# A change to a kernel

A Trainium2 kernel in Tile for eight cores. Each change is traced through the code before it is run; then its result is given, and at the end why.

## The reference

~~~python
import numpy as np
import jax
import jax.numpy as jnp
def _softmax(x, axis=-1):
    return jax.nn.softmax(x, axis=axis)
def _gelu(x):
    return jax.nn.gelu(x, approximate=True)
def _silu(x):
    return jax.nn.silu(x)
def _sigmoid(x):
    return jax.nn.sigmoid(x)
def _layernorm(x, axis=-1, eps=1e-05):
    m = jnp.mean(x, axis=axis, keepdims=True)
    v = jnp.var(x, axis=axis, keepdims=True)
    return (x - m) / jnp.sqrt(v + eps)
def _scatter_add(tgt, idx, src, axis=0):
    return tgt.at[idx].add(src)
def _segment_sum(src, seg, n):
    return jax.ops.segment_sum(src, seg, n)
kernel_name = 'mk_seq_preln_d1_jaxref_r8_f909ba'
def setup_float32(seed: int=0):
    np.random.seed(seed)
    _w = jnp.asarray
    def _L0_attn_setup():
        import jax, jax.numpy as jnp
        import numpy as np
        D_MODEL = 128
        N_HEADS = 16
        D_K = D_MODEL // N_HEADS
        B, S = (4, 256)
        key = jax.random.key(0)
        ks = jax.random.split(key, 9)
        sc = 1.0 / np.sqrt(D_MODEL)
        return {'x': jax.random.normal(ks[0], (B, S, D_MODEL), dtype=jnp.float32), 'Wq': jax.random.normal(ks[1], (D_MODEL, D_MODEL), dtype=jnp.float32) * sc, 'bq': jax.random.normal(ks[2], (D_MODEL,), dtype=jnp.float32) * 0.02, 'Wk': jax.random.normal(ks[3], (D_MODEL, D_MODEL), dtype=jnp.float32) * sc, 'bk': jax.random.normal(ks[4], (D_MODEL,), dtype=jnp.float32) * 0.02, 'Wv': jax.random.normal(ks[5], (D_MODEL, D_MODEL), dtype=jnp.float32) * sc, 'bv': jax.random.normal(ks[6], (D_MODEL,), dtype=jnp.float32) * 0.02, 'Wo': jax.random.normal(ks[7], (D_MODEL, D_MODEL), dtype=jnp.float32) * sc, 'bo': jax.random.normal(ks[8], (D_MODEL,), dtype=jnp.float32) * 0.02}
    _L0_attn_in = _L0_attn_setup()
    def _L0_ffn_setup():
        import jax, jax.numpy as jnp
        import numpy as np
        B, S, D, F, E = (8, 128, 128, 512, 8)
        EPS = 1e-05
        key = jax.random.key(0)
        ks = jax.random.split(key, 4)
        s = 0.02
        return {'input_features': jax.random.normal(ks[0], (B, S, D), jnp.float32), 'centroids': jax.random.normal(ks[1], (E, D), jnp.float32) * 0.1, 'ln_g': jnp.ones((E, D), jnp.float32), 'ln_b': jnp.zeros((E, D), jnp.float32), 'w1': jax.random.normal(ks[2], (E, D, F), jnp.float32) * s, 'b1': jnp.zeros((E, F), jnp.float32), 'w2': jax.random.normal(ks[3], (E, F, D), jnp.float32) * s, 'b2': jnp.zeros((E, D), jnp.float32)}
    _L0_ffn_in = _L0_ffn_setup()
    _d = {'L0_attn_x': _L0_attn_in['x'], 'L0_attn_Wq': _L0_attn_in['Wq'], 'L0_attn_bq': _L0_attn_in['bq'], 'L0_attn_Wk': _L0_attn_in['Wk'], 'L0_attn_bk': _L0_attn_in['bk'], 'L0_attn_Wv': _L0_attn_in['Wv'], 'L0_attn_bv': _L0_attn_in['bv'], 'L0_attn_Wo': _L0_attn_in['Wo'], 'L0_attn_bo': _L0_attn_in['bo'], 'L0_ffn_centroids': _L0_ffn_in['centroids'], 'L0_ffn_ln_g': _L0_ffn_in['ln_g'], 'L0_ffn_ln_b': _L0_ffn_in['ln_b'], 'L0_ffn_w1': _L0_ffn_in['w1'], 'L0_ffn_b1': _L0_ffn_in['b1'], 'L0_ffn_w2': _L0_ffn_in['w2'], 'L0_ffn_b2': _L0_ffn_in['b2']}
    _x0 = _d['L0_attn_x']
    _d['L0_attn_x'] = jax.random.normal(jax.random.fold_in(jax.random.key(0), 1), (4, 1024, 128), dtype=_x0.dtype)
    del _x0
    return _d
def reference_float32(L0_attn_x, L0_attn_Wq, L0_attn_bq, L0_attn_Wk, L0_attn_bk, L0_attn_Wv, L0_attn_bv, L0_attn_Wo, L0_attn_bo, L0_ffn_centroids, L0_ffn_ln_g, L0_ffn_ln_b, L0_ffn_w1, L0_ffn_b1, L0_ffn_w2, L0_ffn_b2):
    def _L0_attn_ref(x, Wq, bq, Wk, bk, Wv, bv, Wo, bo):
        import jax, jax.numpy as jnp
        import numpy as np
        D_MODEL = 128
        N_HEADS = 16
        D_K = D_MODEL // N_HEADS
        B, S = (4, 256)
        b, s, _ = x.shape
        q = (x @ Wq + bq).reshape(b, s, N_HEADS, D_K).transpose(0, 2, 1, 3)
        k = (x @ Wk + bk).reshape(b, s, N_HEADS, D_K).transpose(0, 2, 1, 3)
        v = (x @ Wv + bv).reshape(b, s, N_HEADS, D_K).transpose(0, 2, 1, 3)
        scores = jnp.einsum('bhqd,bhkd->bhqk', q, k) / jnp.sqrt(jnp.float32(D_K))
        attn = jax.nn.softmax(scores, axis=-1)
        out = jnp.einsum('bhqk,bhkd->bhqd', attn, v)
        out = out.transpose(0, 2, 1, 3).reshape(b, s, D_MODEL)
        return out @ Wo + bo
    def _L0_ffn_ref(input_features, centroids, ln_g, ln_b, w1, b1, w2, b2):
        import jax, jax.numpy as jnp
        import numpy as np
        B, S, D, F, E = (8, 128, 128, 512, 8)
        EPS = 1e-05
        x = input_features.reshape(-1, D)
        aff = jax.lax.stop_gradient(x @ centroids.T)
        eid = jnp.argmax(aff, axis=-1)
        alpha = jax.nn.sigmoid(jnp.sum(x * centroids[eid], axis=-1, keepdims=True))
        mu = jnp.mean(x, axis=-1, keepdims=True)
        var = jnp.mean((x - mu) ** 2, axis=-1, keepdims=True)
        xn = (x - mu) * jax.lax.rsqrt(var + EPS)
        xln = xn * ln_g[eid] + ln_b[eid]
        onehot = jax.nn.one_hot(eid, E, dtype=x.dtype)
        ffn = jnp.zeros_like(x)
        for e in range(E):
            h = jax.nn.relu(xln @ w1[e] + b1[e])
            ffn = ffn + onehot[:, e:e + 1] * (h @ w2[e] + b2[e])
        out = x + alpha * ffn
        return out.reshape(input_features.shape)
    x = L0_attn_x
    x = x + _L0_attn_ref(_layernorm(x, axis=-1), L0_attn_Wq, L0_attn_bq, L0_attn_Wk, L0_attn_bk, L0_attn_Wv, L0_attn_bv, L0_attn_Wo, L0_attn_bo)
    x = x + _L0_ffn_ref(_layernorm(x, axis=-1), L0_ffn_centroids, L0_ffn_ln_g, L0_ffn_ln_b, L0_ffn_w1, L0_ffn_b1, L0_ffn_w2, L0_ffn_b2)
    return x
_drawn_inputs = setup_float32
def setup_float32(seed=0):
    import zlib
    import numpy as np
    out = dict(_drawn_inputs(seed))
    spreads = {'L0_ffn_ln_g': (1.0, 0.6),
     'L0_ffn_ln_b': (0.0, 2.0),
     'L0_ffn_b1': (0.0, 0.638),
     'L0_ffn_b2': (0.0, 0.1)}
    factors = {'L0_attn_bq': 21.886, 'L0_attn_bk': 64.0}
    for name, (base, spread) in spreads.items():
        noise = np.random.default_rng([zlib.crc32(name.encode()), seed]).standard_normal(out[name].shape)
        drawn = base * np.exp(spread * noise) if base else spread * noise
        out[name] = jnp.asarray(drawn.astype(out[name].dtype))
    for name, factor in factors.items():
        out[name] = (out[name] * factor).astype(out[name].dtype)
    return out
def setup_inputs():
    return {k: jnp.asarray(v).astype(jnp.bfloat16) for k, v in setup_float32(0).items()}
def reference(**inputs):
    out = reference_float32(**{k: v.astype(jnp.float32) for k, v in inputs.items()})
    return jax.tree.map(lambda v: v.astype(jnp.bfloat16), out)
~~~

## The kernel

This version passes the check below.

~~~python
import math
from concourse import mybir
import concourse.bass as bass
from concourse.masks import make_identity
F32 = mybir.dt.float32
BF = mybir.dt.bfloat16
AF = mybir.ActivationFunctionType
OP = mybir.AluOpType
ET = mybir.EngineType
EPS = 1e-5
NE = 8
ONES2 = 1.0019378662109375
def input_shard_spec():
    return {"L0_attn_x": (("core_a", "core_b"), None, None)}
def kernel(tc, ins, outs):
    nc = tc.nc
    out = outs[0]
    x_in = ins["L0_attn_x"]
    with (
        tc.sbuf_pool(name="cst", bufs=1) as cst,
        tc.sbuf_pool(name="pp", bufs=14) as pp,
        tc.sbuf_pool(name="wk", bufs=2) as wk,
        tc.psum_pool(name="sc", bufs=3) as scp,
        tc.psum_pool(name="ms", bufs=2) as msp,
    ):
        C = lambda shape, dt, name: cst.tile(shape, dt, name=name)
        xt = C([128, 2, 2, 2, 128], BF, "xt")
        xtf = xt[:].rearrange("p a h i d -> p (a h i) d")
        xq = C([128, 2, 2, 128], BF, "xq")
        wraw = {n: C([128, 128], BF, "raw" + n) for n in ("Wq", "Wk", "Wv")}
        brow = C([1, 2, 16, 32], BF, "brow")
        bvb = C([128, 16, 8], BF, "bvb")
        wqp = C([128, 16, 32], BF, "wqp")
        wkp = C([128, 16, 32], BF, "wkp")
        epst = C([128, 1], F32, "epst")
        mhalf = C([128, 4], F32, "mhalf")
        one1 = C([1, 128], BF, "one1")
        ident = C([128, 128], BF, "ident")
        vaug = C([128, 8, 16, 32], BF, "vaug")
        wop = C([128, 4, 128], BF, "wop")
        gbc = C([128, 128], BF, "gbc")
        b1r = C([8, 512], BF, "b1r")
        w1 = C([128, NE, 512], BF, "w1")
        w2 = C([128, 4, NE, 128], BF, "w2")
        b2bc = C([128, NE, 128], BF, "b2bc")
        iota8 = C([128, 8], F32, "iota8")
        identf = C([128, 128], F32, "identf")
        ident3 = C([128, 128], BF, "ident3")
        lastr = C([128, 1], F32, "lastr")
        selc = C([8, 8, 128], BF, "selc")
        mln = C([128, NE, 128], BF, "mln")
        w1p = C([128, NE, 512], BF, "w1p")
        gT = C([128, 72], F32, "gT")
        gTb = C([128, 8], BF, "gTb")
        xT = C([128, 1024], BF, "xT")
        QT = C([128, 4, 512], BF, "QT")
        KT = C([128, 4, 1024], BF, "KT")
        bcol = C([128, 8], F32, "bcol")
        xnb = [C([128, 128], BF, f"xnb{i}") for i in range(2)]
        xbt = C([128, 128], BF, "xbt")
        st = C([128, 8, 6], F32, "st")
        mv = C([128, 8, 2], F32, "mv")
        rstd = C([128, 8], F32, "rstd")
        nmr = C([128, 8], F32, "nmr")
        xh = C([128, 8, 128], BF, "xh")
        with tc.manual_schedule():
            half_pe = nc.tensor.partition_id() % 2
            half_pool = nc.gpsimd.partition_id() % 2
            xv = x_in[0].rearrange("(h p a i) d -> a p h (i d)", h=2, a=2, i=2)
            for a in range(2):
                nc.sync.dma_start(out=xt[:, a].rearrange("p h i d -> p h (i d)"), in_=xv[a])
            for n in ("Wk", "Wq"):
                nc.scalar.dma_start(out=wraw[n][:], in_=ins["L0_attn_" + n][:, :])
            nc.scalar.preload_act_table_set("natural_log_exp_and_others")
            nc.gpsimd.memset(brow[:], 0.0)
            nc.gpsimd.memset(brow[:, 1, :, 8:9], 1.0)
            nc.sync.dma_start(out=brow[:, 1, :, 0:8], in_=ins["L0_attn_bk"][:].rearrange("(o h d) -> o h d", o=1, d=8))
            nc.sync.dma_start(out=brow[:, 0, :, 0:8], in_=ins["L0_attn_bq"][:].rearrange("(o h d) -> o h d", o=1, d=8))
            nc.sync.dma_start(out=wraw["Wv"][:], in_=ins["L0_attn_Wv"][:, :])
            nc.sync.dma_start(out=bvb[:].rearrange("p h d -> p (h d)"), in_=ins["L0_attn_bv"][:].partition_broadcast(128))
            make_identity(nc, ident[:])
            nc.gpsimd.memset(one1[:], 1.0)
            nc.gpsimd.memset(gbc[:], 0.0)
            nc.sync.dma_start(out=gbc[0:8, :], in_=ins["L0_ffn_ln_g"][:, :])
            nc.sync.dma_start(out=gbc[32:40, :], in_=ins["L0_ffn_ln_b"][:, :])
            nc.sync.dma_start(out=gbc[64:72, :], in_=ins["L0_ffn_centroids"][:, :])
            nc.sync.dma_start(out=b1r[:], in_=ins["L0_ffn_b1"][:, :])
            for e in range(0, NE, 2):
                nc.sync.dma_start(out=w1[:, e:e + 2, :], in_=ins["L0_ffn_w1"][e:e + 2, :, :].rearrange("e d f -> d e f"))
            nc.gpsimd.memset(wop[:], 0.0)
            for j in range(4):
                nc.sync.dma_start(
                    out=wop[32 * j:32 * j + 8, :, :],
                    in_=ins["L0_attn_Wo"][:, :].rearrange("(g j d) m -> j d g m", g=4, j=4)[j],
                )
            nc.sync.dma_start(out=wop[8:9, 0, :], in_=ins["L0_attn_bo"][:].rearrange("(o m) -> o m", o=1))
            nc.sync.dma_start(out=b2bc[:].rearrange("p e m -> p (e m)"), in_=ins["L0_ffn_b2"][:, :].rearrange("e m -> (e m)").partition_broadcast(128))
            for f in range(4):
                nc.sync.dma_start(out=w2[:, f], in_=ins["L0_ffn_w2"][:, f * 128:(f + 1) * 128, :].rearrange("e f m -> f e m"))
            nc.gpsimd.memset(vaug[:].bitcast(F32), ONES2)
            nc.gpsimd.memset(mhalf[:], -0.5)
            nc.gpsimd.tensor_copy(lastr[:], ident[:, 127:128])
            nc.gpsimd.tensor_scalar(ident3[:], ident[:], lastr[:], None, op0=OP.subtract)
            nc.gpsimd.memset(ident3[:, 127:128], 0.0)
            nc.gpsimd.memset(selc[:].bitcast(F32), 0.0)
            nc.gpsimd.tensor_copy(selc[:, :, 127:128].rearrange("k e o -> k (e o)"), ident[0:8, 0:8])
            nc.gpsimd.tensor_copy(identf[:], ident[:])
            nc.gpsimd.iota(iota8[:], pattern=[[1, 8]], base=0, channel_multiplier=0, allow_small_or_imprecise_dtypes=True)
            for i in range(2):
                nc.gpsimd.memset(xnb[i][:, 127:128], 1.0)
            nc.gpsimd.tensor_copy(xq[:], xt[:, :, bass.ds(half_pool, 1), :, :].rearrange("p a h i d -> p a (h i) d"))
            nc.vector.memset(epst[:], EPS)
            nc.vector.memset(wkp[:].bitcast(F32), 0.0)
            nc.vector.memset(wqp[:].bitcast(F32), 0.0)
            nc.vector.memset(xbt[:], 1.0)
            def prep_w(dst, n):
                nc.vector.tensor_copy(dst[:, :, 0:8], wraw[n][:].rearrange("p (h d) -> p h d", d=8))
            def stats(i):
                nc.vector.bn_stats(st[:, i, :], xtf[:, i, :])
            def aggr(i):
                nc.vector.bn_aggr(mv[:, i, :], st[:, i, :])
            def norm(i):
                nc.vector.tensor_scalar(xh[:, i, :], xtf[:, i, :], mv[:, i, 0:1], rstd[:, i:i + 1], op0=OP.subtract, op1=OP.mult)
            bp = msp.tile([128, 8], F32, tag="m", name="bp")
            for i in range(8):
                nc.tensor.matmul(bp[:, i:i + 1], brow[:].rearrange("o a h d -> o (a h d)")[:, i * 128:(i + 1) * 128], one1[:, 0:1], start=(i == 0), stop=True, skip_group_check=True)
            prep_w(wkp, "Wk")
            stats(0)
            stats(1)
            aggr(0)
            stats(2)
            aggr(1)
            stats(3)
            aggr(2)
            aggr(3)
            nc.scalar.activation(rstd[:, 0:4], mv[:, 0:4, 1], AF.Ln, bias=epst[:])
            nc.scalar.activation(rstd[:, 0:4], rstd[:, 0:4], AF.Exp, scale=-0.5)
            prep_w(wqp, "Wq")
            nc.vector.tensor_copy(bcol[:], bp[:])
            nc.vector.scalar_tensor_tensor(nmr[:, 2:4], mv[:, 2:4, 0], -1.0, rstd[:, 2:4], op0=OP.mult, op1=OP.mult)
            norm(0)
            norm(1)
            for i in (2, 3):
                nc.scalar.activation(xh[:, i, :], xtf[:, i, :], AF.Identity, scale=rstd[:, i:i + 1], bias=nmr[:, i:i + 1])
            tp = scp.tile([128, 512], BF, tag="s", name="tp")
            for i in range(4):
                nc.tensor.transpose(tp[:, i * 128:(i + 1) * 128], xh[:, i, :], ident[:])
            nc.vector.tensor_copy(xT[:, 0:256], tp[:, 0:256])
            nc.scalar.copy(xT[:, 256:512], tp[:, 256:512])
            wqf = wqp[:].rearrange("p h d -> p (h d)")
            wkf = wkp[:].rearrange("p h d -> p (h d)")
            xTv = xT[:].rearrange("p (a h n) -> p a h n", a=2, h=2)
            def bias_add(dst, src, b):
                nc.vector.tensor_scalar(dst, src, b, None, op0=OP.add)
            kps = scp.tile([128, 512], F32, tag="s", name="kps")
            nc.tensor.matmul(kps[:], wkf[:, 0:128], xT[:, 0:512], start=True, stop=True)
            qps = scp.tile([128, 256], F32, tag="s", name="qps")
            nc.tensor.matmul(qps[:], wqf[:, 0:128], xTv[:, 0, bass.ds(half_pe, 1), :], start=True, stop=True)
            bias_add(KT[:, 0, 0:256], kps[:, 0:256], bcol[:, 4:5])
            nc.scalar.activation(KT[:, 0, 256:512], kps[:, 256:512], AF.Identity, bias=bcol[:, 4:5])
            bias_add(QT[:, 0, 0:256], qps[:], bcol[:, 0:1])
        def proj_q(g, a):
            ps = msp.tile([128, 256], F32, tag="m", name="qps")
            nc.tensor.matmul(ps[:], wqf[:, g * 128:(g + 1) * 128], xTv[:, a, bass.ds(half_pe, 1), :], start=True, stop=True)
            bias_add(QT[:, g, a * 256:(a + 1) * 256], ps[:], bcol[:, g:g + 1])
        def proj_k(g, a):
            ps = msp.tile([128, 512], F32, tag="m", name="kps")
            nc.tensor.matmul(ps[:], wkf[:, g * 128:(g + 1) * 128], xT[:, a * 512:(a + 1) * 512], start=True, stop=True)
            bias_add(KT[:, g, a * 512:(a + 1) * 512], ps[:], bcol[:, 4 + g:5 + g])
        def ln_b():
            for i in range(4, 8):
                stats(i)
                aggr(i)
            nc.gpsimd.tensor_scalar(rstd[:, 4:8], mv[:, 4:8, 1], EPS, None, op0=OP.add)
            nc.gpsimd.tensor_tensor(rstd[:, 4:8], rstd[:, 4:8], mhalf[:], op=OP.pow)
        def ln_c():
            for i in range(4, 8):
                norm(i)
            tp = msp.tile([128, 512], BF, tag="m", name="tp")
            for i in range(4):
                nc.tensor.transpose(tp[:, i * 128:(i + 1) * 128], xh[:, 4 + i, :], ident[:])
            nc.vector.tensor_copy(xT[:, 512:1024], tp[:])
        def proj_v(a):
            ps = msp.tile([128, 4, 16, 8], F32, tag="m", name="vps")
            for i in range(4):
                nc.tensor.matmul(ps[:, i].rearrange("p h d -> p (h d)"), xT[:, (a * 4 + i) * 128:(a * 4 + i + 1) * 128], wraw["Wv"][:], start=True, stop=True)
            nc.vector.tensor_tensor(
                vaug[:, a * 4:a * 4 + 4, :, 0:8], ps[:],
                bvb[:].unsqueeze(1).to_broadcast([128, 4, 16, 8]), op=OP.add)
        sc_scale = 1.0 / math.sqrt(8.0)
        order = [(0, g, a) for a in range(2) for g in range(4)]
        order += [(t, g, a) for t in range(1, 4) for g in range(4) for a in range(2)]
        P = {}
        def scores(t, g, a):
            ss = [scp.tile([128, 2, 512], F32, tag="s", name="s") for _ in range(2)]
            for u in range(4):
                for j in range(4):
                    kt = a * 4 + u
                    nc.tensor.matmul(
                        ss[j // 2][:, j % 2, u * 128:(u + 1) * 128],
                        KT[32 * j:32 * j + 32, g, kt * 128:(kt + 1) * 128],
                        QT[32 * j:32 * j + 32, g, t * 128:(t + 1) * 128],
                        start=True, stop=True,
                    )
            ps = []
            for s in ss:
                p = pp.tile([128, 2, 512], BF, tag="p", name="p")
                nc.scalar.activation(p[:], s[:], AF.Exp, scale=sc_scale)
                ps.append(p)
            P[(t, g, a)] = ps
        obs = {}
        def pv(t, g):
            o = msp.tile([128, 128], F32, tag="m", name="o")
            for a in range(2):
                ps = P.pop((t, g, a))
                for u in range(4):
                    for j in range(4):
                        nc.tensor.matmul(
                            o[32 * j:32 * j + 32, :], vaug[:, a * 4 + u, 4 * g + j, :],
                            ps[j // 2][:, j % 2, u * 128:(u + 1) * 128],
                            start=(a == 0 and u == 0), stop=(a == 1 and u == 3),
                        )
            ot = wk.tile([128, 4, 32], F32, tag="ot", name="ot")
            nc.vector.transpose(ot[:].rearrange("p a d -> p (a d)"), o[:])
            rc = wk.tile([128, 4], F32, tag="rc", name="rc")
            nc.vector.reciprocal(rc[:], ot[:, :, 8])
            on = wk.tile([128, 4, 32], BF, tag="on", name="on")
            nc.vector.tensor_tensor(on[:], ot[:], rc[:].unsqueeze(2).to_broadcast([128, 4, 32]), op=OP.mult)
            ob = wk.tile([128, 128], BF, tag=f"ob{g}", name="ob")
            nc.vector.transpose(ob[:], on[:].rearrange("p a d -> p (a d)"))
            obs[(t, g)] = ob
        def setup_slices():
            def s_gbc():
                ps = msp.tile([128, 128], BF, tag="m", name="gps")
                nc.tensor.transpose(ps[:], gbc[:], ident[:])
                nc.vector.tensor_copy(gT[:], ps[:, 0:72])
                nc.vector.tensor_copy(gTb[:], ps[:, 0:8])
                nc.gpsimd.tensor_tensor(mln[:], ident3[:].unsqueeze(1).to_broadcast([128, NE, 128]), gTb[:].unsqueeze(2).to_broadcast([128, NE, 128]), op=OP.mult)
                nc.gpsimd.tensor_copy(mln[:, :, 127:128].rearrange("p e o -> p (e o)"), gT[:, 32:40])
            yield s_gbc
            for e in range(NE):
                def s_w(e=e):
                    ps = msp.tile([128, 512], F32, tag="m", name="w1ps")
                    nc.tensor.matmul(ps[:], mln[:, e, :], w1[:, e, :], start=True, stop=False)
                    nc.tensor.matmul(ps[:], selc[:, e, :], b1r[:], start=False, stop=True)
                    nc.vector.tensor_copy(w1p[:, e, :], ps[:])
                yield s_w
        every = [cst.tile([128, 8, 128], BF, name=f"every{t}") for t in range(4)]
        mine = [cst.tile([128, 128], BF, name=f"mine{t}") for t in range(4)]
        class Post:
            def __init__(self, t, cc, tail=False):
                self.t, self.cc, self.tail = t, cc, tail
            def ps(self, shape, dt, name):
                if self.tail:
                    return scp.tile(shape, dt, tag="s", name=name)
                return msp.tile(shape, dt, tag="m", name=name)
            def outp(self):
                t = self.t
                ps = self.ps([128, 128], F32, "ops")
                for g in range(4):
                    nc.tensor.matmul(ps[:], obs[(t, g)][:], wop[:, g, :], start=(g == 0), stop=(g == 3))
                x1 = wk.tile([128, 128], F32, tag="x1", name="x1")
                nc.vector.tensor_tensor(x1[:], ps[:], xq[:, t // 2, t % 2, :], op=OP.add)
                s6 = wk.tile([128, 6], F32, tag="s6", name="s6")
                nc.vector.bn_stats(s6[:], x1[:])
                m2 = wk.tile([128, 2], F32, tag="m2", name="m2")
                nc.vector.bn_aggr(m2[:], s6[:])
                ve = wk.tile([128, 2], F32, tag="ve", name="ve")
                nc.vector.tensor_scalar(ve[:, 0:1], m2[:, 1:2], EPS, None, op0=OP.add)
                nc.vector.tensor_scalar(ve[:, 1:2], m2[:, 1:2], 1.0 + EPS, EPS * EPS, op0=OP.mult, op1=OP.add)
                r2 = wk.tile([128, 2], F32, tag="r2", name="r2")
                if self.tail:
                    lv = wk.tile([128, 2], F32, tag="lv", name="lv")
                    nc.scalar.activation(lv[:], ve[:], AF.Ln)
                    nc.scalar.activation(r2[:], lv[:], AF.Exp, scale=-0.5)
                else:
                    nc.gpsimd.tensor_tensor(r2[:], ve[:], mhalf[:, 0:2], op=OP.pow)
                xn = wk.tile([128, 128], F32, tag="xn", name="xn")
                nc.vector.tensor_scalar(xn[:], x1[:], m2[:, 0:1], r2[:, 1:2], op0=OP.subtract, op1=OP.mult)
                xb = xnb[t % 2]
                if not self.tail:
                    nc.gpsimd.tensor_copy(xb[:, 0:127], xn[:, 0:127])
                rho = wk.tile([128, 1], F32, tag="rho", name="rho")
                nc.vector.scalar_tensor_tensor(rho[:], ve[:, 1:2], r2[:, 0:1], r2[:, 1:2], op0=OP.mult, op1=OP.mult)
                xs = wk.tile([128, 128], F32, tag="xs", name="xs")
                nc.gpsimd.tensor_scalar(xs[:], x1[:], m2[:, 0:1], r2[:, 0:1], op0=OP.subtract, op1=OP.mult)
                nc.gpsimd.tensor_add(xs[:], xs[:], x1[:])
                self.xn, self.xs, self.rho, self.xb = xn, xs, rho, xb
            def tr(self):
                ps = self.ps([128, 128], F32, "xnps")
                nc.tensor.transpose(ps[:], self.xn[:], identf[:])
                xnf = wk.tile([128, 128], F32, tag="xnf", name="xnf")
                nc.vector.tensor_copy(xnf[:], ps[:])
                self.xnf = xnf
                if self.tail:
                    nc.scalar.copy(xbt[0:127, :], ps[0:127, :])
            def route(self):
                t = self.t
                ps = self.ps([128, 8], F32, "afps")
                nc.tensor.matmul(ps[:], self.xnf[:], gT[:, 64:72], start=True, stop=True)
                af = wk.tile([128, 8], F32, tag="af", name="af")
                nc.vector.tensor_copy(af[:], ps[:])
                m8 = wk.tile([128, 8], F32, tag="m8", name="m8")
                i8 = wk.tile([128, 8], mybir.dt.uint32, tag="i8", name="i8")
                nc.vector.max_with_indices(out_max=m8[:], out_indices=i8[:], in_=af[:])
                i0 = wk.tile([128, 1], F32, tag="i0", name="i0")
                nc.vector.tensor_copy(i0[:], i8[:, 0:1])
                oh = wk.tile([128, 8], F32, tag="oh", name="oh")
                nc.vector.tensor_scalar(oh[:], iota8[:], i0[:], None, op0=OP.is_equal)
                if not self.tail:
                    ohb = wk.tile([128, 8], BF, tag="ohb", name="ohb")
                    nc.vector.tensor_copy(ohb[:], oh[:])
                    dm = wk.tile([128, NE, 128], BF, tag="dm", name="dm")
                    nc.vector.tensor_tensor(dm[:], ident[:].unsqueeze(1).to_broadcast([128, NE, 128]), ohb[:].unsqueeze(2).to_broadcast([128, NE, 128]), op=OP.mult)
                    self.dm = dm
                z = wk.tile([128, 1], F32, tag="z", name="z")
                nc.vector.tensor_scalar(z[:], m8[:, 0:1], self.rho[:], -80.0, op0=OP.mult, op1=OP.max)
                ez = wk.tile([128, 1], F32, tag="ez", name="ez")
                nc.scalar.activation(ez[:], z[:], AF.Exp, scale=-1.0)
                nc.vector.tensor_scalar(ez[:], ez[:], 1.0, None, op0=OP.add)
                nc.vector.reciprocal(ez[:], ez[:])
                am = wk.tile([128, 8], F32, tag="am", name="am")
                nc.vector.tensor_scalar(am[:], oh[:], ez[:], None, op0=OP.mult)
                self.am = am
                if self.tail:
                    return
                bt = wk.tile([128, NE, 128], F32, tag="bt", name="bt")
                nc.gpsimd.tensor_tensor(bt[:], b2bc[:], am[:].unsqueeze(2).to_broadcast([128, NE, 128]), op=OP.mult)
                nc.gpsimd.tensor_add(bt[:, 0:4, :], bt[:, 0:4, :], bt[:, 4:8, :])
                nc.gpsimd.tensor_add(bt[:, 0:2, :], bt[:, 0:2, :], bt[:, 2:4, :])
                nc.gpsimd.tensor_add(bt[:, 0, :], bt[:, 0, :], bt[:, 1, :])
                nc.gpsimd.tensor_add(self.xs[:], self.xs[:], bt[:, 0, :])
            def xm(self, q):
                if q == 0:
                    self.xmt = wk.tile([128, NE, 128], BF, tag="xm", name="xm")
                    self.ht = wk.tile([128, 4, 128], BF, tag="ht", name="ht")
                ps = self.ps([128, 4, 128], F32, "xmps")
                nc.tensor.matmul(ps[:], self.xb[:], self.dm[:, 4 * q:4 * q + 4, :], start=True, stop=True)
                nc.vector.tensor_copy(self.xmt[:, 4 * q:4 * q + 4, :], ps[:])
            def h(self, f):
                ps = self.ps([128, 128], F32, "hps")
                for e in range(NE):
                    nc.tensor.matmul(ps[:], w1p[:, e, f * 128:(f + 1) * 128], self.xmt[:, e, :], start=(e == 0), stop=(e == NE - 1))
                nc.vector.tensor_scalar(self.ht[:, f, :], ps[:], 0.0, None, op0=OP.max)
            def y(self, q):
                ps = self.ps([128, 2, 128], F32, "yps")
                for f in range(4):
                    nc.tensor.matmul(ps[:], self.ht[:, f, :], w2[:, f, 2 * q:2 * q + 2, :], start=(f == 0), stop=(f == 3))
                self.comb(ps, 2 * q)
            def comb(self, ps, e0):
                for i in range(2):
                    e = e0 + i
                    dst = mine[self.t] if e == NE - 1 else self.xs
                    nc.vector.scalar_tensor_tensor(dst[:], ps[:, i, :], self.am[:, e:e + 1], self.xs[:], op0=OP.mult, op1=OP.add)
                if e0 == NE - 2:
                    cc, t = self.cc, self.t
                    cc.remote_dma_broadcast_einops(every[t][:], mine[t][:], remote_sem=cc.sems[t], repeat="R p f -> S p R f")
                    cc.wait_inc(cc.sems[t], 16, acquire=[every[t][:]])
                    nc.sync.dma_start(out=oview[:, 0:4, t, :], in_=every[t][:, 0:4, :])
                    (nc.scalar if self.tail else nc.sync).dma_start(out=oview[:, 4:8, t, :], in_=every[t][:, 4:8, :])
            def dense(self):
                hts = []
                for e in range(NE):
                    ps = self.ps([128, 4, 128], F32, "hps")
                    for f in range(4):
                        nc.tensor.matmul(ps[:, f, :], w1p[:, e, f * 128:(f + 1) * 128], xbt[:], start=True, stop=True)
                    ht = wk.tile([128, 4, 128], BF, tag=f"hd{e}", name="hd")
                    if e % 2 == 0:
                        nc.scalar.activation(ht[:], ps[:], AF.Relu)
                    else:
                        nc.vector.tensor_scalar(ht[:], ps[:], 0.0, None, op0=OP.max)
                    hts.append(ht)
                for q in range(4):
                    ps = self.ps([128, 2, 128], F32, "yps")
                    nc.tensor.matmul(ps[:], one1[:], b2bc[0:1, 2 * q:2 * q + 2, :], start=True, stop=False, skip_group_check=True)
                    for i in range(2):
                        e = 2 * q + i
                        for f in range(4):
                            nc.tensor.matmul(ps[:, i, :], hts[e][:, f, :], w2[:, f, e, :], start=False, stop=(f == 3), skip_group_check=True)
                    self.comb(ps, 2 * q)
        oview = out[:, :, :].rearrange("b (h p t) d -> p (b h) t d", h=2, t=4)
        with tc.collective(replica_groups=[list(range(8))], shared_outs=[e[:] for e in every], sems=4) as cc:
            with tc.manual_schedule(engines={ET.PE, ET.Activation}):
                todo = {k: [] for k in range(0, 40)}
                def at(k, *fns):
                    todo[k].extend(fns)
                L = lambda f, *a: (lambda: f(*a))
                at(0, L(proj_k, 1, 0), L(proj_q, 1, 0), ln_b)
                at(1, L(proj_k, 2, 0), L(proj_q, 2, 0), ln_c)
                at(2, L(proj_k, 3, 0), L(proj_q, 3, 0), L(proj_k, 0, 1))
                at(3, L(proj_v, 0), L(proj_k, 1, 1))
                at(4, L(proj_k, 2, 1), L(proj_v, 1))
                at(5, L(proj_k, 3, 1), L(proj_q, 0, 1))
                at(6, L(proj_q, 1, 1))
                at(7, L(proj_q, 2, 1))
                at(8, L(proj_q, 3, 1))
                sl = list(setup_slices())
                at(6, sl[0])
                for e, k in enumerate([9, 10, 10, 11, 12, 12, 13, 14]):
                    at(k, sl[1 + e])
                for g in range(4):
                    todo[6 + g].insert(0, L(pv, 0, g))
                    for t in range(1, 4):
                        todo[8 * t + 2 * g + 3].insert(0, L(pv, t, g))
                posts = [Post(t, cc) for t in range(3)] + [Post(3, cc, True)]
                def place(p, b, plan):
                    for k, names in plan.items():
                        for nm in names.split():
                            f = getattr(p, nm.rstrip("0123456789"))
                            at(b + k, L(f, int(nm[-1])) if nm[-1].isdigit() else f)
                place(posts[0], 10, {0: "outp", 2: "tr", 3: "route", 5: "xm0", 6: "xm1", 7: "h0", 8: "h1 h2", 9: "h3", 10: "y0 y1", 11: "y2", 12: "y3"})
                place(posts[1], 18, {0: "outp", 2: "tr", 3: "route", 5: "xm0", 6: "xm1 h0", 7: "h1", 8: "h2 h3", 9: "y0", 10: "y1 y2", 11: "y3"})
                place(posts[2], 26, {0: "outp", 2: "tr", 3: "route", 5: "xm0", 6: "xm1 h0 h1"})
                for k in range(0, 33):
                    if k < 32:
                        scores(*order[k])
                    for fn in todo[k]:
                        fn()
                p2, p3 = posts[2], posts[3]
                pv(3, 3)
                p2.h(2)
                p2.h(3)
                p3.outp()
                for q in range(4):
                    p2.y(q)
                p3.tr()
                p3.route()
                p3.dense()
~~~

## The check

Each version is built for the chip and then run in the instruction-level simulator with its race detector on. The run must end, and the outputs must be finite and agree with the reference within bounds. A version can fail by a data race, a semaphore race, a deadlock, NaN or inf, wrong values, a read of memory that it has not written, or a refusal by the build. The simulator fills memory that was never written with NaN and refuses most reads of bytes that still belong to an earlier tile. Tile gives a tile its slot at its first write; tiles of one tag take their slots in the order in which the code first writes them, while other ready work may be reordered; a deadlock over slots is found when the kernel is built.

## Change 1, to the kernel above

~~~diff
--- before.py
+++ after.py
@@ -9,6 +9,7 @@
 ET = mybir.EngineType
 EPS = 1e-5
 NE = 8
+AVG2 = 0.007826805114746094
 ONES2 = 1.0019378662109375
 def input_shard_spec():
     return {"L0_attn_x": (("core_a", "core_b"), None, None)}
@@ -39,7 +40,8 @@
         vaug = C([128, 8, 16, 32], BF, "vaug")
         wop = C([128, 4, 128], BF, "wop")
         gbc = C([128, 128], BF, "gbc")
-        b1r = C([8, 512], BF, "b1r")
+        b1r = C([128, 512], BF, "b1r")
+        avg = C([128, 128], BF, "avg")
         w1 = C([128, NE, 512], BF, "w1")
         w2 = C([128, 4, NE, 128], BF, "w2")
         b2bc = C([128, NE, 128], BF, "b2bc")
@@ -47,7 +49,7 @@
         identf = C([128, 128], F32, "identf")
         ident3 = C([128, 128], BF, "ident3")
         lastr = C([128, 1], F32, "lastr")
-        selc = C([8, 8, 128], BF, "selc")
+        selc = C([128, 8, 128], BF, "selc")
         mln = C([128, NE, 128], BF, "mln")
         w1p = C([128, NE, 512], BF, "w1p")
         gT = C([128, 72], F32, "gT")
@@ -65,15 +67,14 @@
         xh = C([128, 8, 128], BF, "xh")
         with tc.manual_schedule():
             half_pe = nc.tensor.partition_id() % 2
-            half_pool = nc.gpsimd.partition_id() % 2
             xv = x_in[0].rearrange("(h p a i) d -> a p h (i d)", h=2, a=2, i=2)
             for a in range(2):
                 nc.sync.dma_start(out=xt[:, a].rearrange("p h i d -> p h (i d)"), in_=xv[a])
             for n in ("Wk", "Wq"):
                 nc.scalar.dma_start(out=wraw[n][:], in_=ins["L0_attn_" + n][:, :])
             nc.scalar.preload_act_table_set("natural_log_exp_and_others")
-            nc.gpsimd.memset(brow[:], 0.0)
-            nc.gpsimd.memset(brow[:, 1, :, 8:9], 1.0)
+            nc.vector.memset(brow[:].bitcast(F32), 0.0)
+            nc.vector.memset(brow[:, 1, :, 8:9], 1.0)
             nc.sync.dma_start(out=brow[:, 1, :, 0:8], in_=ins["L0_attn_bk"][:].rearrange("(o h d) -> o h d", o=1, d=8))
             nc.sync.dma_start(out=brow[:, 0, :, 0:8], in_=ins["L0_attn_bq"][:].rearrange("(o h d) -> o h d", o=1, d=8))
             nc.sync.dma_start(out=wraw["Wv"][:], in_=ins["L0_attn_Wv"][:, :])
@@ -81,10 +82,12 @@
             make_identity(nc, ident[:])
             nc.gpsimd.memset(one1[:], 1.0)
             nc.gpsimd.memset(gbc[:], 0.0)
+            nc.gpsimd.memset(b1r[:].bitcast(F32), 0.0)
+            nc.gpsimd.memset(avg[:].bitcast(F32), AVG2)
             nc.sync.dma_start(out=gbc[0:8, :], in_=ins["L0_ffn_ln_g"][:, :])
             nc.sync.dma_start(out=gbc[32:40, :], in_=ins["L0_ffn_ln_b"][:, :])
             nc.sync.dma_start(out=gbc[64:72, :], in_=ins["L0_ffn_centroids"][:, :])
-            nc.sync.dma_start(out=b1r[:], in_=ins["L0_ffn_b1"][:, :])
+            nc.sync.dma_start(out=b1r[0:8, :], in_=ins["L0_ffn_b1"][:, :])
             for e in range(0, NE, 2):
                 nc.sync.dma_start(out=w1[:, e:e + 2, :], in_=ins["L0_ffn_w1"][e:e + 2, :, :].rearrange("e d f -> d e f"))
             nc.gpsimd.memset(wop[:], 0.0)
@@ -103,11 +106,12 @@
             nc.gpsimd.tensor_scalar(ident3[:], ident[:], lastr[:], None, op0=OP.subtract)
             nc.gpsimd.memset(ident3[:, 127:128], 0.0)
             nc.gpsimd.memset(selc[:].bitcast(F32), 0.0)
-            nc.gpsimd.tensor_copy(selc[:, :, 127:128].rearrange("k e o -> k (e o)"), ident[0:8, 0:8])
+            nc.gpsimd.tensor_copy(selc[:, :, 127:128].rearrange("k e o -> k (e o)"), ident[:, 0:8])
             nc.gpsimd.tensor_copy(identf[:], ident[:])
             nc.gpsimd.iota(iota8[:], pattern=[[1, 8]], base=0, channel_multiplier=0, allow_small_or_imprecise_dtypes=True)
             for i in range(2):
                 nc.gpsimd.memset(xnb[i][:, 127:128], 1.0)
+            half_pool = nc.gpsimd.partition_id() % 2
             nc.gpsimd.tensor_copy(xq[:], xt[:, :, bass.ds(half_pool, 1), :, :].rearrange("p a h i d -> p a (h i) d"))
             nc.vector.memset(epst[:], EPS)
             nc.vector.memset(wkp[:].bitcast(F32), 0.0)
@@ -136,29 +140,35 @@
             nc.scalar.activation(rstd[:, 0:4], mv[:, 0:4, 1], AF.Ln, bias=epst[:])
             nc.scalar.activation(rstd[:, 0:4], rstd[:, 0:4], AF.Exp, scale=-0.5)
             prep_w(wqp, "Wq")
+            nc.vector.scalar_tensor_tensor(nmr[:, 3:4], mv[:, 3:4, 0], -1.0, rstd[:, 3:4], op0=OP.mult, op1=OP.mult)
+            for i in range(3):
+                norm(i)
+            nc.scalar.activation(xh[:, 3, :], xtf[:, 3, :], AF.Identity, scale=rstd[:, 3:4], bias=nmr[:, 3:4])
+            tp = scp.tile([128, 2, 1024], BF, tag="s", name="tp")
+            for i in range(4):
+                nc.tensor.transpose(tp[:, i // 2, (i % 2) * 128:(i % 2 + 1) * 128], xh[:, i, :], ident[:])
+            nc.vector.tensor_copy(xT[:, 0:256], tp[:, 0, 0:256])
+            nc.scalar.copy(xT[:, 256:512], tp[:, 1, 0:256])
             nc.vector.tensor_copy(bcol[:], bp[:])
-            nc.vector.scalar_tensor_tensor(nmr[:, 2:4], mv[:, 2:4, 0], -1.0, rstd[:, 2:4], op0=OP.mult, op1=OP.mult)
-            norm(0)
-            norm(1)
-            for i in (2, 3):
-                nc.scalar.activation(xh[:, i, :], xtf[:, i, :], AF.Identity, scale=rstd[:, i:i + 1], bias=nmr[:, i:i + 1])
-            tp = scp.tile([128, 512], BF, tag="s", name="tp")
-            for i in range(4):
-                nc.tensor.transpose(tp[:, i * 128:(i + 1) * 128], xh[:, i, :], ident[:])
-            nc.vector.tensor_copy(xT[:, 0:256], tp[:, 0:256])
-            nc.scalar.copy(xT[:, 256:512], tp[:, 256:512])
             wqf = wqp[:].rearrange("p h d -> p (h d)")
             wkf = wkp[:].rearrange("p h d -> p (h d)")
             xTv = xT[:].rearrange("p (a h n) -> p a h n", a=2, h=2)
             def bias_add(dst, src, b):
                 nc.vector.tensor_scalar(dst, src, b, None, op0=OP.add)
-            kps = scp.tile([128, 512], F32, tag="s", name="kps")
-            nc.tensor.matmul(kps[:], wkf[:, 0:128], xT[:, 0:512], start=True, stop=True)
+            kps = scp.tile([128, 2, 512], F32, tag="s", name="kps")
+            for i in range(2):
+                nc.tensor.matmul(kps[:, i, 0:256], wkf[:, 0:128], xT[:, i * 256:(i + 1) * 256], start=True, stop=True)
             qps = scp.tile([128, 256], F32, tag="s", name="qps")
             nc.tensor.matmul(qps[:], wqf[:, 0:128], xTv[:, 0, bass.ds(half_pe, 1), :], start=True, stop=True)
-            bias_add(KT[:, 0, 0:256], kps[:, 0:256], bcol[:, 4:5])
-            nc.scalar.activation(KT[:, 0, 256:512], kps[:, 256:512], AF.Identity, bias=bcol[:, 4:5])
+            bias_add(KT[:, 0, 0:256], kps[:, 0, 0:256], bcol[:, 4:5])
+            nc.scalar.activation(KT[:, 0, 256:512], kps[:, 1, 0:256], AF.Identity, bias=bcol[:, 4:5])
             bias_add(QT[:, 0, 0:256], qps[:], bcol[:, 0:1])
+            kps1 = msp.tile([128, 512], F32, tag="m", name="kps1")
+            nc.tensor.matmul(kps1[:], wkf[:, 128:256], xT[:, 0:512], start=True, stop=True)
+            bias_add(KT[:, 1, 0:512], kps1[:], bcol[:, 5:6])
+            qps1 = msp.tile([128, 256], F32, tag="m", name="qps1")
+            nc.tensor.matmul(qps1[:], wqf[:, 128:256], xTv[:, 0, bass.ds(half_pe, 1), :], start=True, stop=True)
+            bias_add(QT[:, 1, 0:256], qps1[:], bcol[:, 1:2])
         def proj_q(g, a):
             ps = msp.tile([128, 256], F32, tag="m", name="qps")
             nc.tensor.matmul(ps[:], wqf[:, g * 128:(g + 1) * 128], xTv[:, a, bass.ds(half_pe, 1), :], start=True, stop=True)
@@ -283,8 +293,10 @@
                 rho = wk.tile([128, 1], F32, tag="rho", name="rho")
                 nc.vector.scalar_tensor_tensor(rho[:], ve[:, 1:2], r2[:, 0:1], r2[:, 1:2], op0=OP.mult, op1=OP.mult)
                 xs = wk.tile([128, 128], F32, tag="xs", name="xs")
-                nc.gpsimd.tensor_scalar(xs[:], x1[:], m2[:, 0:1], r2[:, 0:1], op0=OP.subtract, op1=OP.mult)
-                nc.gpsimd.tensor_add(xs[:], xs[:], x1[:])
+                ab = wk.tile([128, 2], F32, tag="ab", name="ab")
+                nc.vector.tensor_scalar(ab[:, 0:1], r2[:, 0:1], 1.0, None, op0=OP.add)
+                nc.vector.scalar_tensor_tensor(ab[:, 1:2], m2[:, 0:1], -1.0, r2[:, 0:1], op0=OP.mult, op1=OP.mult)
+                nc.gpsimd.tensor_scalar(xs[:], x1[:], ab[:, 0:1], ab[:, 1:2], op0=OP.mult, op1=OP.add)
                 self.xn, self.xs, self.rho, self.xb = xn, xs, rho, xb
             def tr(self):
                 ps = self.ps([128, 128], F32, "xnps")
@@ -305,13 +317,11 @@
                 nc.vector.max_with_indices(out_max=m8[:], out_indices=i8[:], in_=af[:])
                 i0 = wk.tile([128, 1], F32, tag="i0", name="i0")
                 nc.vector.tensor_copy(i0[:], i8[:, 0:1])
-                oh = wk.tile([128, 8], F32, tag="oh", name="oh")
+                oh = wk.tile([128, 8], BF, tag="oh", name="oh")
                 nc.vector.tensor_scalar(oh[:], iota8[:], i0[:], None, op0=OP.is_equal)
                 if not self.tail:
-                    ohb = wk.tile([128, 8], BF, tag="ohb", name="ohb")
-                    nc.vector.tensor_copy(ohb[:], oh[:])
                     dm = wk.tile([128, NE, 128], BF, tag="dm", name="dm")
-                    nc.vector.tensor_tensor(dm[:], ident[:].unsqueeze(1).to_broadcast([128, NE, 128]), ohb[:].unsqueeze(2).to_broadcast([128, NE, 128]), op=OP.mult)
+                    nc.gpsimd.tensor_tensor(dm[:], ident[:].unsqueeze(1).to_broadcast([128, NE, 128]), oh[:].unsqueeze(2).to_broadcast([128, NE, 128]), op=OP.mult)
                     self.dm = dm
                 z = wk.tile([128, 1], F32, tag="z", name="z")
                 nc.vector.tensor_scalar(z[:], m8[:, 0:1], self.rho[:], -80.0, op0=OP.mult, op1=OP.max)
@@ -337,47 +347,61 @@
                 ps = self.ps([128, 4, 128], F32, "xmps")
                 nc.tensor.matmul(ps[:], self.xb[:], self.dm[:, 4 * q:4 * q + 4, :], start=True, stop=True)
                 nc.vector.tensor_copy(self.xmt[:, 4 * q:4 * q + 4, :], ps[:])
-            def h(self, f):
-                ps = self.ps([128, 128], F32, "hps")
-                for e in range(NE):
-                    nc.tensor.matmul(ps[:], w1p[:, e, f * 128:(f + 1) * 128], self.xmt[:, e, :], start=(e == 0), stop=(e == NE - 1))
-                nc.vector.tensor_scalar(self.ht[:, f, :], ps[:], 0.0, None, op0=OP.max)
-            def y(self, q):
-                ps = self.ps([128, 2, 128], F32, "yps")
+            def h(self, f, n=1):
+                ps = self.ps([128, n, 128], F32, "hps")
+                for i in range(n):
+                    for e in range(NE):
+                        nc.tensor.matmul(ps[:, i, :], w1p[:, e, (f + i) * 128:(f + i + 1) * 128], self.xmt[:, e, :], start=(e == 0), stop=(e == NE - 1))
+                nc.vector.tensor_scalar(self.ht[:, f:f + n, :], ps[:], 0.0, None, op0=OP.max)
+            def hh(self, q):
+                self.h(2 * q, 2)
+            def y(self, q, n=2):
+                ps = self.ps([128, n, 128], F32, "yps")
                 for f in range(4):
-                    nc.tensor.matmul(ps[:], self.ht[:, f, :], w2[:, f, 2 * q:2 * q + 2, :], start=(f == 0), stop=(f == 3))
-                self.comb(ps, 2 * q)
-            def comb(self, ps, e0):
-                for i in range(2):
+                    nc.tensor.matmul(ps[:], self.ht[:, f, :], w2[:, f, 2 * q:2 * q + n, :], start=(f == 0), stop=(f == 3))
+                self.comb(ps, 2 * q, n)
+            def yy(self, q):
+                self.y(2 * q, 4)
+            def comb(self, ps, e0, n):
+                for i in range(n):
                     e = e0 + i
                     dst = mine[self.t] if e == NE - 1 else self.xs
                     nc.vector.scalar_tensor_tensor(dst[:], ps[:, i, :], self.am[:, e:e + 1], self.xs[:], op0=OP.mult, op1=OP.add)
-                if e0 == NE - 2:
+                if e0 + n == NE:
                     cc, t = self.cc, self.t
                     cc.remote_dma_broadcast_einops(every[t][:], mine[t][:], remote_sem=cc.sems[t], repeat="R p f -> S p R f")
                     cc.wait_inc(cc.sems[t], 16, acquire=[every[t][:]])
                     nc.sync.dma_start(out=oview[:, 0:4, t, :], in_=every[t][:, 0:4, :])
-                    (nc.scalar if self.tail else nc.sync).dma_start(out=oview[:, 4:8, t, :], in_=every[t][:, 4:8, :])
+                    (nc.scalar if t == 3 else nc.sync).dma_start(out=oview[:, 4:8, t, :], in_=every[t][:, 4:8, :])
             def dense(self):
-                hts = []
-                for e in range(NE):
-                    ps = self.ps([128, 4, 128], F32, "hps")
-                    for f in range(4):
-                        nc.tensor.matmul(ps[:, f, :], w1p[:, e, f * 128:(f + 1) * 128], xbt[:], start=True, stop=True)
-                    ht = wk.tile([128, 4, 128], BF, tag=f"hd{e}", name="hd")
-                    if e % 2 == 0:
-                        nc.scalar.activation(ht[:], ps[:], AF.Relu)
-                    else:
-                        nc.vector.tensor_scalar(ht[:], ps[:], 0.0, None, op0=OP.max)
-                    hts.append(ht)
-                for q in range(4):
-                    ps = self.ps([128, 2, 128], F32, "yps")
-                    nc.tensor.matmul(ps[:], one1[:], b2bc[0:1, 2 * q:2 * q + 2, :], start=True, stop=False, skip_group_check=True)
+                hts = {}
+                def hd(e):
+                    ps = scp.tile([128, 2, 4, 128], F32, tag="s", name="hps")
+                    for i in range(2):
+                        for f in range(4):
+                            nc.tensor.matmul(ps[:, i, f, :], w1p[:, e + i, f * 128:(f + 1) * 128], xbt[:], start=True, stop=True)
+                        ht = wk.tile([128, 4, 128], BF, tag=f"hd{e + i}", name="hd")
+                        if i == 0:
+                            nc.scalar.activation(ht[:], ps[:, i], AF.Relu)
+                        else:
+                            nc.vector.tensor_scalar(ht[:], ps[:, i], 0.0, None, op0=OP.max)
+                        hts[e + i] = ht
+                def yd(q):
+                    ps = msp.tile([128, 2, 128], F32, tag="m", name="yps")
+                    nc.tensor.matmul(ps[:], avg[:], b2bc[:, 2 * q:2 * q + 2, :], start=True, stop=False, skip_group_check=True)
                     for i in range(2):
                         e = 2 * q + i
                         for f in range(4):
                             nc.tensor.matmul(ps[:, i, :], hts[e][:, f, :], w2[:, f, e, :], start=False, stop=(f == 3), skip_group_check=True)
-                    self.comb(ps, 2 * q)
+                    self.comb(ps, 2 * q, 2)
+                hd(0)
+                hd(2)
+                hd(4)
+                yd(0)
+                hd(6)
+                yd(1)
+                yd(2)
+                yd(3)
         oview = out[:, :, :].rearrange("b (h p t) d -> p (b h) t d", h=2, t=4)
         with tc.collective(replica_groups=[list(range(8))], shared_outs=[e[:] for e in every], sems=4) as cc:
             with tc.manual_schedule(engines={ET.PE, ET.Activation}):
@@ -385,32 +409,32 @@
                 def at(k, *fns):
                     todo[k].extend(fns)
                 L = lambda f, *a: (lambda: f(*a))
-                at(0, L(proj_k, 1, 0), L(proj_q, 1, 0), ln_b)
-                at(1, L(proj_k, 2, 0), L(proj_q, 2, 0), ln_c)
-                at(2, L(proj_k, 3, 0), L(proj_q, 3, 0), L(proj_k, 0, 1))
-                at(3, L(proj_v, 0), L(proj_k, 1, 1))
-                at(4, L(proj_k, 2, 1), L(proj_v, 1))
-                at(5, L(proj_k, 3, 1), L(proj_q, 0, 1))
-                at(6, L(proj_q, 1, 1))
-                at(7, L(proj_q, 2, 1))
-                at(8, L(proj_q, 3, 1))
+                at(0, L(proj_k, 2, 0), L(proj_q, 2, 0), ln_b)
+                at(1, L(proj_k, 3, 0), L(proj_q, 3, 0))
+                at(2, ln_c, L(proj_k, 0, 1), L(proj_v, 0))
+                at(3, L(proj_k, 1, 1), L(proj_k, 2, 1))
+                at(4, L(proj_v, 1), L(proj_k, 3, 1))
+                at(5, L(proj_q, 0, 1), L(proj_q, 1, 1))
+                at(6, L(proj_q, 2, 1))
+                at(7, L(proj_q, 3, 1))
                 sl = list(setup_slices())
-                at(6, sl[0])
-                for e, k in enumerate([9, 10, 10, 11, 12, 12, 13, 14]):
-                    at(k, sl[1 + e])
+                at(8, sl[0])
                 for g in range(4):
                     todo[6 + g].insert(0, L(pv, 0, g))
                     for t in range(1, 4):
                         todo[8 * t + 2 * g + 3].insert(0, L(pv, t, g))
                 posts = [Post(t, cc) for t in range(3)] + [Post(3, cc, True)]
-                def place(p, b, plan):
+                def place(b, plan):
                     for k, names in plan.items():
                         for nm in names.split():
+                            p, nm = posts[int(nm[0])], nm[1:]
                             f = getattr(p, nm.rstrip("0123456789"))
                             at(b + k, L(f, int(nm[-1])) if nm[-1].isdigit() else f)
-                place(posts[0], 10, {0: "outp", 2: "tr", 3: "route", 5: "xm0", 6: "xm1", 7: "h0", 8: "h1 h2", 9: "h3", 10: "y0 y1", 11: "y2", 12: "y3"})
-                place(posts[1], 18, {0: "outp", 2: "tr", 3: "route", 5: "xm0", 6: "xm1 h0", 7: "h1", 8: "h2 h3", 9: "y0", 10: "y1 y2", 11: "y3"})
-                place(posts[2], 26, {0: "outp", 2: "tr", 3: "route", 5: "xm0", 6: "xm1 h0 h1"})
+                for e, k in enumerate([10, 11, 12, 13, 14, 14, 16, 17]):
+                    at(k, sl[1 + e])
+                place(0, {10: "0outp", 12: "0tr", 13: "0route", 15: "0xm0", 16: "0xm1",
+                          18: "0hh0 1outp", 20: "0hh1 1tr", 21: "1route", 22: "0yy0", 23: "1xm0", 24: "0yy1 1xm1",
+                          25: "1h0", 26: "1h1 2outp", 27: "1h2", 28: "1h3 2tr", 29: "2route 1y0", 30: "1y1 1y2", 31: "2xm0 1y3", 32: "2xm1 2h0 2h1"})
                 for k in range(0, 33):
                     if k < 32:
                         scores(*order[k])
@@ -418,6 +442,7 @@
                         fn()
                 p2, p3 = posts[2], posts[3]
                 pv(3, 3)
+                p2.tail = True
                 p2.h(2)
                 p2.h(3)
                 p3.outp()
~~~

### Trace

**Step 1. Hunks in order.**
- `AVG2` is added, as a float32 constant for a bf16 tile.
- `b1r` and `selc` grow from 8 to 128 partitions. `avg` is new.
- `half_pool` moves down. The `brow` memsets move to VectorE. `b1r` and `avg` get memsets, and the b1 DMA goes to rows 0:8.
- The `selc` copy takes all of `ident[:, 0:8]`.
- Prologue: `norm` for tiles 0 to 2, ScalarE for tile 3. `tp` and `kps` span two banks. The `bcol` copy is later. `kps1` and `qps1` are added in tag "m".
- `outp`: `xs` comes from `ab`. `route`: `oh` is bf16 and `dm` moves to GpSimd.
- `h`, `y` and `comb` take a width. `hh` and `yy` are new.
- `dense`: two-bank `hps` in "s", `yps` in "m", bias through `avg`.
- The plan over `todo` is rewritten, and `p2.tail = True` is set after the loop.

**Step 2. Are the constants right?** bf16 1/128 is 0x3C00. The float32 word 0x3C003C00 is 2^-7 × (1 + 15360/8388608) = 0.0078268051, which is `AVG2`, so every bf16 of `avg` is 1/128. `avg.T @ b2bc` sums 128 equal copies, each divided by 128, which gives b2. All 128 rows of `b2bc` come from the `partition_broadcast(128)` DMA. The value closes.

**Step 3. Are the wide `selc` and `b1r` defined in every row?** `selc[k, e, 127] = ident[k, e]` is 1 only where k = e < 8. Rows 8 to 127 are zero, and the memset covers the rest. `b1r` rows 8 to 127 come from `nc.gpsimd.memset(b1r[:].bitcast(F32), 0.0)`, traced before the DMA into `b1r[0:8, :]`, so no NaN is multiplied by zero. The tile dependency orders memset, DMA and matmul.

**Step 4. `brow`.** Both VectorE memsets are traced before the two DMAs, and those before the `bp` matmuls. The row is 1024 bf16, so the float32 view is whole. `half_pool` is now computed just before its only reader, `xq`.

**Step 5. Prologue values and banks.** `nmr` is now written only at column 3, and the only reader is `bias=nmr[:, 3:4]`. `norm(2)` reads `mv` and `rstd`, both written. `tp` is 2×1024×2 = 4096 bytes. Transposes 0 and 1 go to bank 0, 2 and 3 to bank 1. VectorE reads `tp[:, 0, 0:256]` and ScalarE reads `tp[:, 1, 0:256]`. The Trainium skill calls two engines in one bank and quadrant a collision, reads included; here the banks differ. `kps` is 4096 bytes with the same split. Slot size in "s" is two banks, and 3×2 + 2×1 = 8 banks, all of PSUM.

Could the added "m" tiles block? `bp` holds one slot and `kps1` takes the other. `qps1` needs `bp` released by the `bcol` copy, which VectorE does right after the `xT` copy, ahead of every `bias_add`. TensorE order is kps, qps, kps1, qps1, and VectorE drains in that order. No wait points forward. Columns 128:256 of `wkf` and `wqf` with `bcol` 5 and 1 are group 1.

**Step 6. Does each score find its K and Q?** `scores(*order[k])` runs before `todo[k]`.
- k=0 uses g0 and k=1 uses g1, both from the prologue.
- k=2 uses g2 from trip 0. k=3 uses g3 from trip 1.
- k=4 needs `KT[:, 0, 512:]`, from `proj_k(0, 1)` in trip 2, which follows `ln_c` there.
- k=5 and 6 use trip 3. k=7 uses `proj_k(3, 1)` from trip 4.
- k=16, t=2, needs `QT[:, g, 256:512]`, written in trips 5 to 7.
- `pv(0, 0)` in trip 6 needs `proj_v(0)` (trip 2) and `proj_v(1)` (trip 4).

The `pv` places are unchanged, so the 14 "p" slots see the same demand: trip 6 fills 14, and trip 7 waits on `pv(0, 0)`, issued earlier.

**Step 7. The new plan string.** "0hh0" gives `posts[0]`, `hh`, 0; "1xm1" gives `posts[1]`, `xm`, 1; "2outp" has no trailing digit. `sl[0]` at 8 precedes `sl[1]` at 10, and the last `w1p` slice at 17 precedes "0hh0" at 18. `outp` at 10, 18 and 26 follows the last `pv` of its t at 9, 17 and 25. The largest key, 32, is run by `range(0, 33)`.

**Step 8. Do two-deep "wk" tags still cover the longer life of post 0?**
- `xs`: post 2 writes at 26; the last use by post 0 is "0yy1" at 24. Post 3 writes after the loop; post 1 ends at 31.
- `am`: post 2 at 29, after 24.
- `xm`: post 2 at 31; post 0 last reads at 20.
- `ht`: post 2 at 32, after 24.
- `dm`: post 2 at 29, post 0 read at 16.
- `ob{g}`: t=2 from 19 on, t=0 read at 10; t=3 from 27 on, t=1 read at 18.

Every release precedes the next first write in code order, so a slot cycle needs an edge that is not there.

**Step 9. `outp` and `route` arithmetic.** `x1*(r+1) + (-m*r)` equals `(x1-m)*r + x1`. Both pointer scalars are float32, as the Trainium skill requires of two scalars in one VectorE instruction; this one runs on GpSimd with SBUF operands only. `oh` holds 0 and 1, exact in bf16; `am` reads it with a float32 scalar and writes float32. `dm` on GpSimd has no PSUM operand.

**Step 10. Wider `h` and `y`.** `hh(1)` calls `h(2, 2)`: group i=0 finishes before group i=1 starts in the same bank. The second start clears bits, not data, and nothing is added to the first group later. `yy(1)` calls `y(2, 4)`: `w2` columns 4 to 7, N=512, one bank, and `comb(ps, 4, 4)` reaches `e0 + n == NE`. The two-wide path ends at 6+2. The broadcast fires once per post, in order t=0, 1, 2, 3.

**Step 11. Tail.** `p2.tail` now moves only the PSUM pool of `h` and `y`, because its `outp`, `tr` and `route` already ran; the store queue is chosen by `t == 3`. In `dense`, `ps[:, i]` is exactly one bank: ScalarE reads bank 0 while TensorE fills bank 1. `hd(6)` needs the slot of `hd(0)`, drained by ScalarE and VectorE without any later matmul. `yd(q)` reads experts 2q and 2q+1, made by `hd(2q)`, always issued before. The `avg` matmul's start covers 256 columns and sets their bits, so the expert matmuls accumulate. `xbt` row 127 is 1.0 from its memset.

**Step 12. Weighing.** Space grows by a few hundred bytes. No fault was found. The riskiest new access is the full 128-row read of `b1r`, closed by its memset ahead of the DMA; next is the two-engine read of `kps`, closed by its bank split. The forecast is that the check passes; what remains open is the unprinted scheduling of VectorE and GpSimd work.

Verdict before the run: it passes the check (chance of passing: 90 in 100).

### Result

The version passed the check.

## Why change 1 passed

A near version gave wrong values:

~~~text
AssertionError: relative error 1.800244e+00 > 2e-2
assert 1.8002443406862265 < 0.02
~~~

From that version to this one:

~~~diff
--- before.py
+++ after.py
@@ -10,5 +10,5 @@
 EPS = 1e-5
 NE = 8
-AVG2 = 0.0078276395797729492
+AVG2 = 0.007826805114746094
 ONES2 = 1.0019378662109375
 def input_shard_spec():
~~~

The easiest place to break is the `b2` bias in `dense`. The old code multiplied one row of ones by `b2bc[0:1, ...]`. The new code multiplies `avg` by all 128 equal rows of `b2bc`, so every bf16 in `avg` must be 1/128. `nc.gpsimd.memset(avg[:].bitcast(F32), AVG2)` fills two bf16 elements with each float32 word, so both halves of the word must be right.

`AVG2 = 0.007826805114746094` is 2^-7 × (1 + 15360/8388608), the word 0x3C003C00. Both halves are 1/128, and 128 × b2/128 gives b2.

The near version's 0.0078276395797729492 is 2^-7 × (1 + 16256/8388608), the word 0x3C003F80. One half is 1/128 and the other, 0x3F80, is 1.0. `avg` is the stationary operand, so its columns are output rows: every second token of the last tile received 128 × b2 instead of b2, which stays finite. That fits `relative error 1.800244e+00 > 2e-2`. Only this constant differs between the two versions.

The deciding rule comes from the code: the bit pattern of a float32 fill viewed as bf16. The matmul form, `lhsT.T @ rhs`, is in the Trainium skill's TensorE page. The pass is a simulator result; no run on a chip is shown.

The trace in hindsight. The forecast was right. Step 2 decided it: it decoded the word as 0x3C003C00 and tied 1/128 to 128 broadcast rows, exactly the property that the near version lacks. Two reasons are loose. Step 9 says float32 is required, while the rule asks only that the two pointer scalars share a dtype. Step 12 lists the two-engine read of `kps` as a new access, although the kernel before the change already read `kps` with VectorE and ScalarE, and only the bank split is new. The recount agrees on 8 PSUM banks, 14 "p" tiles by trip 6, `pv` ends at 9, 17 and 25, and the two-deep "wk" lifetimes. The pass settles for the simulator the open doubt in step 12 about unprinted VectorE and GpSimd scheduling, and the slot-cycle question in steps 5 and 8. No second fault was named.

To carry over. When a bf16 tile is filled through a float32 view, decode both 16-bit halves of the constant's word, and multiply the value by the number of rows that the matmul sums.
